# A change to a kernel

A Trainium2 kernel in Tile for eight cores. Each change is traced through the code before it is run; then its result is given, and at the end why.

## The inputs

From the reference program:

~~~python
kernel_name = 'mk_xattn_ffn_d1_seqx_r8_f3c8b1'
~~~

The reference program's inputs, by name, type and shape, before any split over the cores:

~~~text
x: bfloat16 [64, 64, 256]
ctx_2048: bfloat16 [64, 64, 256]
L0_xattn_Wq: bfloat16 [64, 64]
L0_xattn_bq: bfloat16 [64]
L0_xattn_Wk: bfloat16 [64, 64]
L0_xattn_bk: bfloat16 [64]
L0_xattn_Wv: bfloat16 [64, 64]
L0_xattn_bv: bfloat16 [64]
L0_xattn_Wo: bfloat16 [64, 64]
L0_xattn_bo: bfloat16 [64]
L0_ffn_Wr: bfloat16 [16, 256]
L0_ffn_bias: bfloat16 [16]
L0_ffn_Wg: bfloat16 [16, 256, 128]
L0_ffn_Wu: bfloat16 [16, 256, 128]
L0_ffn_Wd: bfloat16 [16, 128, 256]
L0_ffn_sWg: bfloat16 [256, 128]
L0_ffn_sWu: bfloat16 [256, 128]
L0_ffn_sWd: bfloat16 [128, 256]
~~~

## The kernel

This version passes the check below.

~~~python
import math
import ml_dtypes
import numpy as np
import concourse.bass as bass
import concourse.tile as tile
from concourse import mybir
_N_CORES = 8
BF = mybir.dt.bfloat16
F32 = mybir.dt.float32
U32 = mybir.dt.uint32
ACT = mybir.ActivationFunctionType
ALU = mybir.AluOpType
E = 16
def input_shard_spec():
    ax = ("core_a", "core_b", "hbm")
    return {"x": (ax, None, None), "ctx_2048": (ax, None, None)}
def _consts():
    bf = ml_dtypes.bfloat16
    pq = np.zeros((64, 256), np.float32)
    pk = np.zeros((64, 256), np.float32)
    for h in range(8):
        for r in range(32):
            col = h * 32 + r
            ch = r % 8
            for m, rot in ((pq, r >= 16), (pk, (r // 8) % 2 == 1)):
                if not rot:
                    m[h * 8 + ch, col] = 1.0
                elif ch < 4:
                    m[h * 8 + ch + 4, col] = -1.0
                else:
                    m[h * 8 + ch - 4, col] = 1.0
    cb = np.zeros((128, 640), np.float32)
    cb[:64, 0:256] = pq
    cb[:64, 256:512] = pk
    cb[:, 512:640] = np.eye(128)
    inv = (1.0 / 10000.0 ** (np.arange(0, 8, 2, dtype=np.float32) / 8)).astype(np.float32)
    t = np.arange(256, dtype=np.float32)
    ct = np.zeros((128, 512 + 16), np.float32)
    for p in range(128):
        r = p % 32
        f = (t * inv[r % 4]).astype(np.float32)
        ct[p, 0:256] = np.sin(f) if r >= 16 else np.cos(f)
        ct[p, 256:512] = np.sin(f) if (r // 8) % 2 else np.cos(f)
    ct[:, 512:528] = np.arange(16)
    return cb.astype(bf), ct
def kernel(tc: tile.TileContext, ins: dict, outs: list) -> None:
    nc = tc.nc
    out = outs[0]
    x, ctx = ins["x"], ins["ctx_2048"]
    g_ = lambda n: ins["L0_ffn_" + n]
    a_ = lambda n: ins["L0_xattn_" + n]
    cb_np, ct_np = _consts()
    cb_d = nc.inline_tensor(cb_np, name="k_cb")
    ct_d = nc.inline_tensor(ct_np, name="k_ct")
    PS = bass.MemoryType.PSUM
    with (
        tc.tile_pool(name="cst", bufs=1) as cst,
        tc.tile_pool(name="wk", bufs=2) as wk,
        tc.tile_pool(name="psS", bufs=2, space=PS) as psS,
        tc.tile_pool(name="psW", bufs=2, space=PS) as psW,
        tc.tile_pool(name="psV", bufs=1, space=PS) as psV,
        tc.tile_pool(name="psY", bufs=1, space=PS) as psY,
    ):
        xs = cst.tile([128, 4, 256], BF, name="xs")
        nc.sync.dma_start(out=xs[:], in_=x.rearrange("(q two) c t -> (two c) q t", two=2))
        cs = cst.tile([128, 4, 256], BF, name="cs")
        nc.scalar.dma_start(out=cs[:], in_=ctx.rearrange("(q two) c t -> (two c) q t", two=2))
        cb = cst.tile([128, 640], BF, name="cb")
        nc.gpsimd.dma_start(out=cb[:], in_=cb_d[:, :])
        w4 = cst.tile([64, 4, 2, 64], BF, name="w4")
        for i, (n, eng) in enumerate((("Wq", nc.sync), ("Wk", nc.scalar), ("Wv", nc.sync), ("Wo", nc.scalar))):
            eng.dma_start(out=w4[:, i, 0, :], in_=a_(n)[:, :])
        ct = cst.tile([128, 528], F32, name="ct")
        nc.gpsimd.dma_start(out=ct[:], in_=ct_d[:, :])
        bqk = cst.tile([64, 2], BF, name="bqk")
        bvo = cst.tile([128, 2], BF, name="bvo")
        with nc.allow_non_contiguous_dma(reason="small bias columns"):
            nc.sync.dma_start(out=bqk[:, 0:1], in_=a_("bq")[:].unsqueeze(1))
            nc.scalar.dma_start(out=bqk[:, 1:2], in_=a_("bk")[:].unsqueeze(1))
            for hf in range(2):
                nc.gpsimd.dma_start(out=bvo[64 * hf : 64 * hf + 64, 0:1], in_=a_("bv")[:].unsqueeze(1))
                nc.gpsimd.dma_start(out=bvo[64 * hf : 64 * hf + 64, 1:2], in_=a_("bo")[:].unsqueeze(1))
        wr = cst.tile([16, 256], BF, name="wr")
        nc.sync.dma_start(out=wr[:], in_=g_("Wr")[:, :])
        rb = cst.tile([128, 16], BF, name="rb")
        nc.sync.dma_start(out=rb[:], in_=g_("bias")[:].unsqueeze(0).to_broadcast((128, 16)))
        wg = cst.tile([128, 17, 2, 128], BF, name="wg")
        wu = cst.tile([128, 17, 2, 128], BF, name="wu")
        wd = cst.tile([128, 17, 256], BF, name="wd")
        for t_, n in ((wg, "Wg"), (wu, "Wu")):
            nc.sync.dma_start(out=t_[:, 16, :, :], in_=g_("s" + n).rearrange("(k p) i -> p k i", p=128))
        nc.sync.dma_start(out=wd[:, 16, :], in_=g_("sWd")[:, :])
        for e0 in (0, 8):
            for t_, n in ((wg, "Wg"), (wu, "Wu")):
                nc.sync.dma_start(
                    out=t_[:, e0 : e0 + 8, :, :],
                    in_=g_(n)[e0 : e0 + 8].rearrange("e (k p) i -> p e k i", p=128),
                )
            nc.sync.dma_start(out=wd[:, e0 : e0 + 8, :], in_=g_("Wd")[e0 : e0 + 8].rearrange("e i h -> i e h"))
        ident = cb[:, 512:640]
        nc.vector.tensor_copy(w4[:, :, 1, :], w4[:, :, 0, :])
        wqk = cst.tile([128, 2, 256], BF, name="wqk")
        for i in range(2):
            ps = psW.tile([128, 512], F32, name="wps", tag="w")
            nc.tensor.matmul(
                ps[:, :256], w4[:, i, :, :].rearrange("p a b -> p (a b)"), cb[:64, i * 256 : (i + 1) * 256], start=True, stop=True
            )
            nc.vector.tensor_copy(wqk[:, i, :], ps[:, :256])
        bexp = cst.tile([128, 4], F32, name="bexp")
        ps = psW.tile([128, 512], F32, name="wps", tag="w")
        for i in range(2):
            for gq in range(2):
                c0 = i * 2 + gq
                nc.tensor.matmul(
                    ps[:, c0 : c0 + 1],
                    cb[:64, i * 256 + gq * 128 : i * 256 + gq * 128 + 128],
                    bqk[:, i : i + 1],
                    start=True,
                    stop=True,
                )
        nc.vector.tensor_copy(bexp[:], ps[:, 0:4])
        wvo = cst.tile([128, 2, 128], BF, name="wvo")
        nc.vector.memset(wvo[:], 0.0)
        ps = psW.tile([128, 512], F32, name="wps", tag="w")
        for i in range(2):
            nc.tensor.matmul(
                ps[:, i * 64 : i * 64 + 64], w4[:, 2 + i, :, :].rearrange("p a b -> p (a b)"), ident[:64, :64], start=True, stop=True
            )
        for hf in range(2):
            sl = slice(64 * hf, 64 * hf + 64)
            nc.vector.tensor_copy(wvo[sl, :, sl], ps[sl, 0:128].rearrange("p (i c) -> p i c", i=2))
        ps = psW.tile([128, 512], F32, name="wps", tag="w")
        nc.tensor.matmul(ps[:, 0:1], wvo[:, 1, :], bvo[:, 0:1], start=True, stop=True)
        boe = cst.tile([128, 1], F32, name="boe")
        nc.vector.tensor_tensor(boe[:], ps[:, 0:1], bvo[:, 1:2], ALU.add)
        wrT = cst.tile([128, 2, 16], BF, name="wrT")
        psb = psW.tile([128, 1024], BF, name="wpsb", tag="w")
        for k in range(2):
            nc.tensor.transpose(psb[:, k * 16 : k * 16 + 16], wr[:, k * 128 : k * 128 + 128], ident[:16, :16])
        nc.vector.tensor_copy(wrT[:], psb[:, 0:32].rearrange("p (k e) -> p k e", k=2))
        powc = cst.tile([128, 4], F32, name="powc")
        nc.gpsimd.memset(powc[:], -0.5)
        xn = cst.tile([128, 4, 256], BF, name="xn")
        for q in range(4):
            st = wk.tile([128, 6], F32, name="st1", bufs=4)
            mv = wk.tile([128, 2], F32, name="mv1", bufs=4)
            rs = wk.tile([128, 2], F32, name="rs1", bufs=4)
            nc.vector.bn_stats(st[:], xs[:, q, :])
            nc.vector.bn_aggr(mv[:], st[:])
            nc.gpsimd.tensor_scalar_add(rs[:, 1:2], mv[:, 1:2], 1e-5)
            nc.gpsimd.tensor_tensor(rs[:, 0:1], rs[:, 1:2], powc[:, 0:1], ALU.pow)
            nc.vector.tensor_scalar(xn[:, q, :], xs[:, q, :], mv[:, 0:1], rs[:, 0:1], ALU.subtract, ALU.mult)
        va = cst.tile([128, 8, 2, 8, 9], BF, name="va")
        nc.gpsimd.memset(va[:, :, :, :, 8:9], 1.0)
        def v_proj(q):
            ps = psW.tile([128, 512], F32, name="wps", tag="w")
            for sh in range(2):
                nc.tensor.matmul(
                    ps[:, sh * 128 : sh * 128 + 128], cs[:, q, sh * 128 : sh * 128 + 128], wvo[:, 0, :], start=True, stop=True
                )
            for b in range(2):
                nc.vector.tensor_copy(
                    va[:, 2 * q + b, :, :, 0:8],
                    ps[:, 0:256].rearrange("p (sh b h c) -> p sh b h c", sh=2, b=2, h=8)[:, :, b],
                )
        def qk_proj(b):
            q, pb = b // 2, 64 * (b % 2)
            res = []
            for i, src in ((0, xn), (1, cs)):
                ps = psW.tile([128, 512], F32, name="wps", tag="w")
                d = wk.tile([128, 2, 256], BF, name="qe" if i == 0 else "ke", bufs=3)
                for gq in range(2):
                    nc.tensor.matmul(
                        ps[:, gq * 256 : gq * 256 + 256],
                        wqk[pb : pb + 64, i, gq * 128 : gq * 128 + 128],
                        src[pb : pb + 64, q, :],
                        start=True,
                        stop=True,
                    )
                for gq in range(2):
                    nc.vector.scalar_tensor_tensor(
                        d[:, gq, :],
                        ps[:, gq * 256 : gq * 256 + 256],
                        bexp[:, 2 * i + gq : 2 * i + gq + 1],
                        ct[:, i * 256 : i * 256 + 256],
                        ALU.add,
                        ALU.mult,
                    )
                res.append(d)
            return res
        def attention(b, qe, ke, att):
            pv = psV.tile([128, 2, 8, 9], F32, name="pv")
            for hp in range(4):
                gq, j0 = hp // 2, 2 * (hp % 2)
                s = psS.tile([128, 2, 2, 256], F32, name="s", tag="s")
                for sh in range(2):
                    for jj in range(2):
                        r = slice(32 * (j0 + jj), 32 * (j0 + jj) + 32)
                        nc.tensor.matmul(
                            s[:, jj, sh, :], ke[r, gq, sh * 128 : sh * 128 + 128], qe[r, gq, :], start=True, stop=True
                        )
                p = wk.tile([128, 2, 2, 256], BF, name="p", bufs=3)
                nc.scalar.activation(p[:], s[:], ACT.Exp, scale=1.0 / math.sqrt(8.0))
                for jj in range(2):
                    h = 2 * hp + jj
                    for th in range(2):
                        for sh in range(2):
                            nc.tensor.matmul(
                                pv[:, th, h, :],
                                p[:, jj, sh, th * 128 : th * 128 + 128],
                                va[:, b, sh, h, :],
                                start=(sh == 0),
                                stop=(sh == 1),
                            )
            rec = wk.tile([128, 2, 8, 1], F32, name="rec")
            nc.vector.reciprocal(rec[:], pv[:, :, :, 8:9])
            nc.vector.tensor_tensor(
                att[:, :, b % 2, :].rearrange("p th (h c) -> p th h c", h=8),
                pv[:, :, :, 0:8],
                rec[:].to_broadcast((128, 2, 8, 8)),
                ALU.mult,
            )
        def post_attn(q, att, x1, hT, wts):
            psb = psW.tile([128, 1024], BF, name="wpsb", tag="w")
            for th in range(2):
                nc.tensor.transpose(
                    psb[:, th * 128 : th * 128 + 128], att[:, th, :, :].rearrange("p b o -> p (b o)"), ident
                )
            attT = wk.tile([128, 256], BF, name="attT")
            nc.vector.tensor_copy(attT[:], psb[:, 0:256])
            ps = psW.tile([128, 512], F32, name="wps", tag="w")
            nc.tensor.matmul(ps[:, 0:256], wvo[:, 1, :], attT[:], start=True, stop=True)
            c = q % 2
            xr = x1[:, c, :]
            nc.vector.scalar_tensor_tensor(xr, ps[:, 0:256], boe[:, 0:1], xs[:, q, :], ALU.add, ALU.add)
            st = wk.tile([128, 6], F32, name="st2")
            mv = wk.tile([128, 2], F32, name="mv2")
            rs = wk.tile([128, 2], F32, name="rs2")
            nc.vector.bn_stats(st[:], xr)
            nc.vector.bn_aggr(mv[:], st[:])
            nc.gpsimd.tensor_scalar_add(rs[:, 1:2], mv[:, 1:2], 1e-5)
            nc.gpsimd.tensor_tensor(rs[:, 0:1], rs[:, 1:2], powc[:, 0:1], ALU.pow)
            hn = wk.tile([128, 256], F32, name="hn")
            hl = wk.tile([128, 2, 256], BF, name="hl")
            nc.vector.tensor_scalar(hn[:], xr, mv[:, 0:1], rs[:, 0:1], ALU.subtract, ALU.mult)
            nc.vector.tensor_copy(hl[:, 0, :], hn[:])
            nc.gpsimd.tensor_tensor(hl[:, 1, :], hn[:], hl[:, 0, :], ALU.subtract)
            psb = psW.tile([128, 1024], BF, name="wpsb", tag="w")
            for l in range(2):
                for k in range(2):
                    nc.tensor.transpose(
                        psb[:, (2 * l + k) * 128 : (2 * l + k) * 128 + 128], hl[:, l, k * 128 : k * 128 + 128], ident
                    )
            hlo = wk.tile([128, 2, 128], BF, name="hlo")
            ts = slice(c * 128, c * 128 + 128)
            nc.vector.tensor_copy(hT[:, :, ts], psb[:, 0:256].rearrange("p (k t) -> p k t", k=2))
            nc.vector.tensor_copy(hlo[:], psb[:, 256:512].rearrange("p (k t) -> p k t", k=2))
            ps = psW.tile([128, 512], F32, name="wps", tag="w")
            for k in range(2):
                nc.tensor.matmul(ps[:, 0:16], hT[:, k, ts], wrT[:, k, :], start=(k == 0), stop=False)
            for k in range(2):
                nc.tensor.matmul(ps[:, 0:16], hlo[:, k, :], wrT[:, k, :], start=False, stop=(k == 1))
            lg = wk.tile([128, 16], F32, name="lg")
            nc.vector.tensor_tensor(lg[:], ps[:, 0:16], rb[:], ALU.add)
            m8 = wk.tile([128, 8], F32, name="m8")
            i8 = wk.tile([128, 8], U32, name="i8")
            i8f = wk.tile([128, 2], F32, name="i8f")
            sm = wk.tile([128, 8], F32, name="sm")
            ex = wk.tile([128, 16], F32, name="ex")
            mk = wk.tile([128, 2, 16], F32, name="mk")
            wt = wk.tile([128, 16], BF, name="wt")
            nc.vector.max(m8[:], lg[:])
            nc.vector.max_index(i8[:], m8[:], lg[:])
            nc.vector.tensor_scalar(sm[:, 0:1], m8[:, 0:1], -1.0, None, ALU.mult)
            nc.vector.tensor_copy(i8f[:], i8[:, 0:2])
            nc.scalar.activation(ex[:], lg[:], ACT.Exp, bias=sm[:, 0:1], accum_out=sm[:, 1:2])
            nc.scalar.activation(sm[:, 2:3], m8[:, 1:2], ACT.Exp, bias=sm[:, 0:1])
            nc.vector.tensor_scalar(mk[:, 0, :], ct[:, 512:528], i8f[:, 0:1], None, ALU.is_equal)
            nc.vector.scalar_tensor_tensor(mk[:, 1, :], ct[:, 512:528], i8f[:, 1:2], mk[:, 0, :], ALU.is_equal, ALU.add)
            nc.vector.scalar_tensor_tensor(sm[:, 3:4], sm[:, 1:2], 1e-9, sm[:, 2:3], ALU.mult, ALU.add)
            nc.vector.tensor_scalar(sm[:, 4:5], sm[:, 3:4], 1.0, 2.0, ALU.add, ALU.mult)
            nc.vector.reciprocal(sm[:, 5:6], sm[:, 4:5])
            nc.vector.scalar_tensor_tensor(wt[:], ex[:], sm[:, 5:6], mk[:, 1, :], ALU.mult, ALU.mult)
            psb = psW.tile([128, 1024], BF, name="wpsb", tag="w")
            nc.tensor.transpose(psb[:16, 0:128], wt[:], ident)
            nc.vector.tensor_copy(wts[:, ts], psb[:16, 0:128])
        def ffn(hf, hT, wb, x1, pool, per):
            y = psY.tile([128, 2, 256], F32, name="y")
            order = [16] + list(range(16))
            groups = [order[0:1]] + [order[i : i + per] for i in range(1, 17, per)]
            for gi, es in enumerate(groups):
                n = len(es)
                if per == 1:
                    gt = psW.tile([128, 512], F32, name="wps", tag="w")
                    gu = gt[:].rearrange("p (a w t) -> p a w t", a=1, w=2)
                else:
                    gt = psS.tile([128, 2, 2, 256], F32, name="s", tag="s")
                    gu = gt[:, 0:n]
                for a, e in enumerate(es):
                    for w, wt_ in ((0, wg), (1, wu)):
                        for k in range(2):
                            nc.tensor.matmul(gu[:, a, w, :], wt_[:, e, k, :], hT[:, k, :], start=(k == 0), stop=(k == 1))
                th = wk.tile([128, per, 256], F32, name=f"th{per}", bufs=3)
                av = wk.tile([128, per, 256], F32, name=f"av{per}", bufs=3)
                bv_ = wk.tile([128, per, 256], BF, name=f"bv{per}", bufs=4)
                nc.scalar.activation(th[:, 0:n], gu[:, :, 0, :], ACT.Tanh, scale=0.5)
                nc.vector.scalar_tensor_tensor(av[:, 0:n], th[:, 0:n], 1.0, gu[:, :, 0, :], ALU.add, ALU.mult)
                if es[0] == 16:
                    nc.vector.scalar_tensor_tensor(bv_[:, 0:n], av[:, 0:n], 0.5, gu[:, :, 1, :], ALU.mult, ALU.mult)
                    cv = bv_
                else:
                    nc.vector.tensor_tensor(bv_[:, 0:n], av[:, 0:n], gu[:, :, 1, :], ALU.mult)
                    cv = wk.tile([128, per, 256], BF, name=f"cv{per}", bufs=4)
                    eng = nc.gpsimd if gi % 2 == 0 else nc.vector
                    eng.tensor_tensor(cv[:, 0:n], bv_[:, 0:n], wb[:, es[0] : es[0] + n, :], ALU.mult)
                for a, e in enumerate(es):
                    for c in range(2):
                        nc.tensor.matmul(
                            y[:, c, :],
                            cv[:, a, c * 128 : c * 128 + 128],
                            wd[:, e, :],
                            start=(gi == 0 and c == 0),
                            stop=(gi == len(groups) - 1 and a == n - 1),
                            skip_group_check=True,
                        )
            mine = wk.tile([128, 2, 256], BF, name="mine")
            nc.vector.tensor_tensor(mine[:], y[:], x1[:], ALU.add)
            return mine
        every = [cst.tile([128, 8, 512], BF, name=f"every{h}") for h in range(2)]
        def gather(hf, mine):
            with tc.collective(replica_groups=[list(range(8))], shared_outs=[every[hf][:]], sems=1) as cc:
                (recv,) = cc.sems
                inc = cc.remote_dma_broadcast_einops(
                    every[hf][:], mine[:].rearrange("p c t -> p (c t)"), remote_sem=recv, repeat="R p f -> S p R f"
                )
                cc.wait_inc(recv, inc, acquire=[every[hf][:]])
            ov = out.rearrange("(r s two) c t -> s (two c) r t", s=4, two=2)
            for c in range(2):
                eng = nc.sync
                eng.dma_start(out=ov[2 * hf + c], in_=every[hf][:, :, c * 256 : c * 256 + 256])
        for hf in range(2):
            x1 = cst.tile([128, 2, 256], F32, name=f"x1_{hf}")
            hT = cst.tile([128, 2, 256], BF, name=f"hT_{hf}")
            wts = cst.tile([16, 256], BF, name=f"wts_{hf}")
            wb = cst.tile([128, 16, 256], BF, name=f"wb_{hf}")
            for q in (2 * hf, 2 * hf + 1):
                att = wk.tile([128, 2, 2, 64], BF, name="att")
                v_proj(q)
                for b in (2 * q, 2 * q + 1):
                    qe, ke = qk_proj(b)
                    attention(b, qe, ke, att)
                post_attn(q, att, x1, hT, wts)
            scr = nc.dram_tensor(f"k_scr{hf}", [16, 256], BF)
            nc.sync.dma_start(out=scr[:, :], in_=wts[:])
            nc.sync.dma_start(out=wb[:], in_=scr[:, :].unsqueeze(0).to_broadcast((128, 16, 256)))
            mine = ffn(hf, hT, wb, x1, None, 1 if hf == 0 else 2)
            gather(hf, mine)
~~~

## The check

Each version is built for the chip and then run in the instruction-level simulator with its race detector on. The run must end, and the outputs must be finite and agree with the reference within bounds. A version can fail by a data race, a semaphore race, a deadlock, NaN or inf, wrong values, a read of memory that it has not written, or a refusal by the build. The simulator fills memory that was never written with NaN and refuses most reads of bytes that still belong to an earlier tile. Tile gives a tile its slot at its first write; tiles of one tag take their slots in the order in which the code first writes them, while other ready work may be reordered; a deadlock over slots is found when the kernel is built.

## Change 1, to the kernel above

~~~diff
--- before.py
+++ after.py
@@ -16,31 +16,25 @@
     return {"x": (ax, None, None), "ctx_2048": (ax, None, None)}
 def _consts():
     bf = ml_dtypes.bfloat16
-    pq = np.zeros((64, 256), np.float32)
-    pk = np.zeros((64, 256), np.float32)
+    cb = np.zeros((128, 384), np.float32)
     for h in range(8):
-        for r in range(32):
-            col = h * 32 + r
-            ch = r % 8
-            for m, rot in ((pq, r >= 16), (pk, (r // 8) % 2 == 1)):
-                if not rot:
-                    m[h * 8 + ch, col] = 1.0
-                elif ch < 4:
-                    m[h * 8 + ch + 4, col] = -1.0
+        g, j = h // 4, h % 4
+        for ch in range(8):
+            col = g * 32 + ch * 4 + j
+            for d in (0, 64):
+                cb[h * 8 + ch, col + d] = 1.0
+                if ch < 4:
+                    cb[h * 8 + ch + 4, 128 + col + d] = -1.0
                 else:
-                    m[h * 8 + ch - 4, col] = 1.0
-    cb = np.zeros((128, 640), np.float32)
-    cb[:64, 0:256] = pq
-    cb[:64, 256:512] = pk
-    cb[:, 512:640] = np.eye(128)
+                    cb[h * 8 + ch - 4, 128 + col + d] = 1.0
+    cb[:, 256:384] = np.eye(128)
     inv = (1.0 / 10000.0 ** (np.arange(0, 8, 2, dtype=np.float32) / 8)).astype(np.float32)
     t = np.arange(256, dtype=np.float32)
     ct = np.zeros((128, 512 + 16), np.float32)
     for p in range(128):
-        r = p % 32
-        f = (t * inv[r % 4]).astype(np.float32)
-        ct[p, 0:256] = np.sin(f) if r >= 16 else np.cos(f)
-        ct[p, 256:512] = np.sin(f) if (r // 8) % 2 else np.cos(f)
+        f = (t * inv[((p % 32) // 4) % 4]).astype(np.float32)
+        ct[p, 0:256] = np.cos(f)
+        ct[p, 256:512] = np.sin(f)
     ct[:, 512:528] = np.arange(16)
     return cb.astype(bf), ct
 def kernel(tc: tile.TileContext, ins: dict, outs: list) -> None:
@@ -61,99 +55,122 @@
         tc.tile_pool(name="psV", bufs=1, space=PS) as psV,
         tc.tile_pool(name="psY", bufs=1, space=PS) as psY,
     ):
+        wtile = lambda: psW.tile([128, 512], F32, name="wps", tag="w")
+        wtileb = lambda: psW.tile([128, 1024], BF, name="wpsb", tag="w")
         xs = cst.tile([128, 4, 256], BF, name="xs")
         nc.sync.dma_start(out=xs[:], in_=x.rearrange("(q two) c t -> (two c) q t", two=2))
+        cb = cst.tile([128, 384], BF, name="cb")
+        nc.scalar.dma_start(out=cb[:], in_=cb_d[:, :])
+        w4 = cst.tile([64, 4, 2, 64], BF, name="w4")
+        nc.sync.dma_start(out=w4[:, 1, 0, :], in_=a_("Wk")[:, :])
         cs = cst.tile([128, 4, 256], BF, name="cs")
         nc.scalar.dma_start(out=cs[:], in_=ctx.rearrange("(q two) c t -> (two c) q t", two=2))
-        cb = cst.tile([128, 640], BF, name="cb")
-        nc.gpsimd.dma_start(out=cb[:], in_=cb_d[:, :])
-        w4 = cst.tile([64, 4, 2, 64], BF, name="w4")
-        for i, (n, eng) in enumerate((("Wq", nc.sync), ("Wk", nc.scalar), ("Wv", nc.sync), ("Wo", nc.scalar))):
-            eng.dma_start(out=w4[:, i, 0, :], in_=a_(n)[:, :])
+        nc.sync.dma_start(out=w4[:, 0, 0, :], in_=a_("Wq")[:, :])
+        nc.sync.dma_start(out=w4[:, 2, 0, :], in_=a_("Wv")[:, :])
         ct = cst.tile([128, 528], F32, name="ct")
         nc.gpsimd.dma_start(out=ct[:], in_=ct_d[:, :])
         bqk = cst.tile([64, 2], BF, name="bqk")
         bvo = cst.tile([128, 2], BF, name="bvo")
+        dmy = cst.tile([128, 2], F32, name="dmy")
         with nc.allow_non_contiguous_dma(reason="small bias columns"):
-            nc.sync.dma_start(out=bqk[:, 0:1], in_=a_("bq")[:].unsqueeze(1))
-            nc.scalar.dma_start(out=bqk[:, 1:2], in_=a_("bk")[:].unsqueeze(1))
+            nc.gpsimd.dma_start(out=bqk[:, 0:1], in_=a_("bq")[:].unsqueeze(1))
+            nc.gpsimd.dma_start(out=bqk[:, 1:2], in_=a_("bk")[:].unsqueeze(1))
+            nc.sync.dma_start(out=w4[:, 3, 0, :], in_=a_("Wo")[:, :])
             for hf in range(2):
-                nc.gpsimd.dma_start(out=bvo[64 * hf : 64 * hf + 64, 0:1], in_=a_("bv")[:].unsqueeze(1))
-                nc.gpsimd.dma_start(out=bvo[64 * hf : 64 * hf + 64, 1:2], in_=a_("bo")[:].unsqueeze(1))
+                nc.sync.dma_start(out=bvo[64 * hf : 64 * hf + 64, 0:1], in_=a_("bv")[:].unsqueeze(1))
+                nc.sync.dma_start(out=bvo[64 * hf : 64 * hf + 64, 1:2], in_=a_("bo")[:].unsqueeze(1))
+        nc.vector.memset(dmy[:], 0.0)
+        nc.scalar.activation(dmy[:, 0:1], dmy[:, 1:2], ACT.Exp)
         wr = cst.tile([16, 256], BF, name="wr")
-        nc.sync.dma_start(out=wr[:], in_=g_("Wr")[:, :])
         rb = cst.tile([128, 16], BF, name="rb")
-        nc.sync.dma_start(out=rb[:], in_=g_("bias")[:].unsqueeze(0).to_broadcast((128, 16)))
         wg = cst.tile([128, 17, 2, 128], BF, name="wg")
         wu = cst.tile([128, 17, 2, 128], BF, name="wu")
         wd = cst.tile([128, 17, 256], BF, name="wd")
-        for t_, n in ((wg, "Wg"), (wu, "Wu")):
-            nc.sync.dma_start(out=t_[:, 16, :, :], in_=g_("s" + n).rearrange("(k p) i -> p k i", p=128))
-        nc.sync.dma_start(out=wd[:, 16, :], in_=g_("sWd")[:, :])
-        for e0 in (0, 8):
+        def late_loads():
+            nc.sync.dma_start(out=wr[:], in_=g_("Wr")[:, :])
+            nc.sync.dma_start(out=rb[:], in_=g_("bias")[:].unsqueeze(0).to_broadcast((128, 16)))
             for t_, n in ((wg, "Wg"), (wu, "Wu")):
-                nc.sync.dma_start(
-                    out=t_[:, e0 : e0 + 8, :, :],
-                    in_=g_(n)[e0 : e0 + 8].rearrange("e (k p) i -> p e k i", p=128),
-                )
-            nc.sync.dma_start(out=wd[:, e0 : e0 + 8, :], in_=g_("Wd")[e0 : e0 + 8].rearrange("e i h -> i e h"))
-        ident = cb[:, 512:640]
-        nc.vector.tensor_copy(w4[:, :, 1, :], w4[:, :, 0, :])
-        wqk = cst.tile([128, 2, 256], BF, name="wqk")
-        for i in range(2):
-            ps = psW.tile([128, 512], F32, name="wps", tag="w")
-            nc.tensor.matmul(
-                ps[:, :256], w4[:, i, :, :].rearrange("p a b -> p (a b)"), cb[:64, i * 256 : (i + 1) * 256], start=True, stop=True
-            )
-            nc.vector.tensor_copy(wqk[:, i, :], ps[:, :256])
-        bexp = cst.tile([128, 4], F32, name="bexp")
-        ps = psW.tile([128, 512], F32, name="wps", tag="w")
-        for i in range(2):
-            for gq in range(2):
-                c0 = i * 2 + gq
-                nc.tensor.matmul(
-                    ps[:, c0 : c0 + 1],
-                    cb[:64, i * 256 + gq * 128 : i * 256 + gq * 128 + 128],
-                    bqk[:, i : i + 1],
-                    start=True,
-                    stop=True,
-                )
-        nc.vector.tensor_copy(bexp[:], ps[:, 0:4])
+                nc.sync.dma_start(out=t_[:, 16, :, :], in_=g_("s" + n).rearrange("(k p) i -> p k i", p=128))
+            nc.sync.dma_start(out=wd[:, 16, :], in_=g_("sWd")[:, :])
+            for e0 in (0, 8):
+                for t_, n in ((wg, "Wg"), (wu, "Wu")):
+                    nc.sync.dma_start(
+                        out=t_[:, e0 : e0 + 8, :, :],
+                        in_=g_(n)[e0 : e0 + 8].rearrange("e (k p) i -> p e k i", p=128),
+                    )
+                nc.sync.dma_start(out=wd[:, e0 : e0 + 8, :], in_=g_("Wd")[e0 : e0 + 8].rearrange("e i h -> i e h"))
+        ident = cb[:, 256:384]
+        wbd = cst.tile([128, 2, 2, 128], BF, name="wbd")
+        nc.gpsimd.memset(wbd[:], 0.0)
+        km = [cst.tile([128, 4, 256], BF, name=f"km{q}") for q in range(4)]
+        for q in range(4):
+            nc.gpsimd.memset(km[q][:], 0.0)
+        va = cst.tile([128, 8, 2, 8, 9], BF, name="va")
+        nc.gpsimd.memset(va[:, :, :, :, 8:9], 1.0)
+        powc = cst.tile([128, 4], F32, name="powc")
+        nc.gpsimd.memset(powc[:], -0.5)
         wvo = cst.tile([128, 2, 128], BF, name="wvo")
         nc.vector.memset(wvo[:], 0.0)
-        ps = psW.tile([128, 512], F32, name="wps", tag="w")
-        for i in range(2):
+        bexp = cst.tile([128, 4], F32, name="bexp")
+        def prep_qk(i):
+            nc.vector.tensor_copy(w4[:, i, 1, :], w4[:, i, 0, :])
+            ps = wtile()
             nc.tensor.matmul(
-                ps[:, i * 64 : i * 64 + 64], w4[:, 2 + i, :, :].rearrange("p a b -> p (a b)"), ident[:64, :64], start=True, stop=True
+                ps[:, :128],
+                w4[:, i, :, :].rearrange("p a b -> p (a b)"),
+                cb[:64, 0:256].rearrange("p (r d o) -> p r d o", r=2, d=2)[:, :, 0, :],
+                start=True,
+                stop=True,
             )
-        for hf in range(2):
-            sl = slice(64 * hf, 64 * hf + 64)
-            nc.vector.tensor_copy(wvo[sl, :, sl], ps[sl, 0:128].rearrange("p (i c) -> p i c", i=2))
-        ps = psW.tile([128, 512], F32, name="wps", tag="w")
-        nc.tensor.matmul(ps[:, 0:1], wvo[:, 1, :], bvo[:, 0:1], start=True, stop=True)
+            for hf in range(2):
+                sl = slice(64 * hf, 64 * hf + 64)
+                nc.vector.tensor_copy(wbd[sl, i, :, sl], ps[sl, 0:128].rearrange("p (r o) -> p r o", r=2))
+        def prep_bias():
+            ps = wtile()
+            for i in range(2):
+                for r in range(2):
+                    c0 = i * 2 + r
+                    nc.tensor.matmul(
+                        ps[:, c0 : c0 + 1], cb[:64, r * 128 : r * 128 + 128], bqk[:, i : i + 1], start=True, stop=True
+                    )
+            nc.vector.tensor_copy(bexp[:], ps[:, 0:4])
+        def prep_vo(i):
+            nc.vector.tensor_copy(w4[:, 2 + i, 1, :], w4[:, 2 + i, 0, :])
+            ps = wtile()
+            nc.tensor.matmul(
+                ps[:, 0:64], w4[:, 2 + i, :, :].rearrange("p a b -> p (a b)"), ident[:64, :64], start=True, stop=True
+            )
+            for hf in range(2):
+                sl = slice(64 * hf, 64 * hf + 64)
+                nc.vector.tensor_copy(wvo[sl, i, sl], ps[sl, 0:64])
         boe = cst.tile([128, 1], F32, name="boe")
-        nc.vector.tensor_tensor(boe[:], ps[:, 0:1], bvo[:, 1:2], ALU.add)
         wrT = cst.tile([128, 2, 16], BF, name="wrT")
-        psb = psW.tile([128, 1024], BF, name="wpsb", tag="w")
-        for k in range(2):
-            nc.tensor.transpose(psb[:, k * 16 : k * 16 + 16], wr[:, k * 128 : k * 128 + 128], ident[:16, :16])
-        nc.vector.tensor_copy(wrT[:], psb[:, 0:32].rearrange("p (k e) -> p k e", k=2))
-        powc = cst.tile([128, 4], F32, name="powc")
-        nc.gpsimd.memset(powc[:], -0.5)
+        def prep_late():
+            prep_vo(1)
+            ps = wtile()
+            nc.tensor.matmul(ps[:, 0:1], wvo[:, 1, :], bvo[:, 0:1], start=True, stop=True)
+            nc.vector.tensor_tensor(boe[:], ps[:, 0:1], bvo[:, 1:2], ALU.add)
+            psb = wtileb()
+            for k in range(2):
+                nc.tensor.transpose(psb[:, k * 16 : k * 16 + 16], wr[:, k * 128 : k * 128 + 128], ident[:16, :16])
+            nc.vector.tensor_copy(wrT[:], psb[:, 0:32].rearrange("p (k e) -> p k e", k=2))
         xn = cst.tile([128, 4, 256], BF, name="xn")
-        for q in range(4):
-            st = wk.tile([128, 6], F32, name="st1", bufs=4)
-            mv = wk.tile([128, 2], F32, name="mv1", bufs=4)
-            rs = wk.tile([128, 2], F32, name="rs1", bufs=4)
-            nc.vector.bn_stats(st[:], xs[:, q, :])
-            nc.vector.bn_aggr(mv[:], st[:])
-            nc.gpsimd.tensor_scalar_add(rs[:, 1:2], mv[:, 1:2], 1e-5)
-            nc.gpsimd.tensor_tensor(rs[:, 0:1], rs[:, 1:2], powc[:, 0:1], ALU.pow)
-            nc.vector.tensor_scalar(xn[:, q, :], xs[:, q, :], mv[:, 0:1], rs[:, 0:1], ALU.subtract, ALU.mult)
-        va = cst.tile([128, 8, 2, 8, 9], BF, name="va")
-        nc.gpsimd.memset(va[:, :, :, :, 8:9], 1.0)
+        mv1 = cst.tile([128, 4, 2], F32, name="mv1")
+        rs1 = cst.tile([128, 2, 4], F32, name="rs1")
+        def ln1(qs):
+            q0, n = qs[0], len(qs)
+            for q in qs:
+                st = wk.tile([128, 6], F32, name="st1", bufs=4)
+                nc.vector.bn_stats(st[:], xs[:, q, :])
+                nc.vector.bn_aggr(mv1[:, q, :], st[:])
+            nc.vector.tensor_scalar(rs1[:, 0, q0 : q0 + n], mv1[:, q0 : q0 + n, 1], 1e-5, None, ALU.add)
+            nc.gpsimd.tensor_tensor(rs1[:, 1, q0 : q0 + n], rs1[:, 0, q0 : q0 + n], powc[:, 0:n], ALU.pow)
+            for q in qs:
+                nc.vector.tensor_scalar(
+                    xn[:, q, :], xs[:, q, :], mv1[:, q, 0:1], rs1[:, 1, q : q + 1], ALU.subtract, ALU.mult
+                )
         def v_proj(q):
-            ps = psW.tile([128, 512], F32, name="wps", tag="w")
+            ps = wtile()
             for sh in range(2):
                 nc.tensor.matmul(
                     ps[:, sh * 128 : sh * 128 + 128], cs[:, q, sh * 128 : sh * 128 + 128], wvo[:, 0, :], start=True, stop=True
@@ -163,55 +180,64 @@
                     va[:, 2 * q + b, :, :, 0:8],
                     ps[:, 0:256].rearrange("p (sh b h c) -> p sh b h c", sh=2, b=2, h=8)[:, :, b],
                 )
-        def qk_proj(b):
-            q, pb = b // 2, 64 * (b % 2)
-            res = []
-            for i, src in ((0, xn), (1, cs)):
-                ps = psW.tile([128, 512], F32, name="wps", tag="w")
-                d = wk.tile([128, 2, 256], BF, name="qe" if i == 0 else "ke", bufs=3)
-                for gq in range(2):
+        qd = [cst.tile([128, 256], BF, name=f"qd{q}") for q in range(4)]
+        def qk_proj(q, i):
+            src = (xn, cs)[i]
+            ps = wtile()
+            for r in range(2):
+                nc.tensor.matmul(
+                    ps[:, r * 256 : r * 256 + 256], wbd[:, i, r, :], src[:, q, :], start=True, stop=True
+                )
+            tmp = wk.tile([128, 2, 256], F32, name="rot", bufs=3)
+            for r in range(2):
+                nc.vector.scalar_tensor_tensor(
+                    tmp[:, r, :],
+                    ps[:, r * 256 : r * 256 + 256],
+                    bexp[:, 2 * i + r : 2 * i + r + 1],
+                    ct[:, r * 256 : r * 256 + 256],
+                    ALU.add,
+                    ALU.mult,
+                )
+            eng = nc.vector if q == 0 else nc.gpsimd
+            if i == 0:
+                eng.tensor_tensor(qd[q][:], tmp[:, 0, :], tmp[:, 1, :], ALU.add)
+            else:
+                kd = wk.tile([128, 256], BF, name="kd", bufs=2)
+                eng.tensor_tensor(kd[:], tmp[:, 0, :], tmp[:, 1, :], ALU.add)
+                for j in range(4):
+                    nc.sync.dma_start(out=km[q][j::4, j, :], in_=kd[j::4, :])
+        pvs = {}
+        def scores(u):
+            b, j = u // 4, u % 4
+            q = b // 2
+            s = psS.tile([128, 2, 2, 256], F32, name="s", tag="s")
+            for sh in range(2):
+                for g in range(2):
+                    r = slice(32 * (2 * (b % 2) + g), 32 * (2 * (b % 2) + g) + 32)
                     nc.tensor.matmul(
-                        ps[:, gq * 256 : gq * 256 + 256],
-                        wqk[pb : pb + 64, i, gq * 128 : gq * 128 + 128],
-                        src[pb : pb + 64, q, :],
-                        start=True,
-                        stop=True,
+                        s[:, g, sh, :], km[q][r, j, sh * 128 : sh * 128 + 128], qd[q][r, :], start=True, stop=True
                     )
-                for gq in range(2):
-                    nc.vector.scalar_tensor_tensor(
-                        d[:, gq, :],
-                        ps[:, gq * 256 : gq * 256 + 256],
-                        bexp[:, 2 * i + gq : 2 * i + gq + 1],
-                        ct[:, i * 256 : i * 256 + 256],
-                        ALU.add,
-                        ALU.mult,
-                    )
-                res.append(d)
-            return res
-        def attention(b, qe, ke, att):
-            pv = psV.tile([128, 2, 8, 9], F32, name="pv")
-            for hp in range(4):
-                gq, j0 = hp // 2, 2 * (hp % 2)
-                s = psS.tile([128, 2, 2, 256], F32, name="s", tag="s")
-                for sh in range(2):
-                    for jj in range(2):
-                        r = slice(32 * (j0 + jj), 32 * (j0 + jj) + 32)
+            p = wk.tile([128, 2, 2, 256], BF, name="p", bufs=3)
+            nc.scalar.activation(p[:], s[:], ACT.Exp, scale=1.0 / math.sqrt(8.0))
+            return p
+        def pvmm(u, p):
+            b, j = u // 4, u % 4
+            if j == 0:
+                pvs[b] = psV.tile([128, 2, 8, 9], F32, name="pv")
+            pv = pvs[b]
+            for g in range(2):
+                h = 4 * g + j
+                for th in range(2):
+                    for sh in range(2):
                         nc.tensor.matmul(
-                            s[:, jj, sh, :], ke[r, gq, sh * 128 : sh * 128 + 128], qe[r, gq, :], start=True, stop=True
+                            pv[:, th, h, :],
+                            p[:, g, sh, th * 128 : th * 128 + 128],
+                            va[:, b, sh, h, :],
+                            start=(sh == 0),
+                            stop=(sh == 1),
                         )
-                p = wk.tile([128, 2, 2, 256], BF, name="p", bufs=3)
-                nc.scalar.activation(p[:], s[:], ACT.Exp, scale=1.0 / math.sqrt(8.0))
-                for jj in range(2):
-                    h = 2 * hp + jj
-                    for th in range(2):
-                        for sh in range(2):
-                            nc.tensor.matmul(
-                                pv[:, th, h, :],
-                                p[:, jj, sh, th * 128 : th * 128 + 128],
-                                va[:, b, sh, h, :],
-                                start=(sh == 0),
-                                stop=(sh == 1),
-                            )
+        def norm(b, att):
+            pv = pvs.pop(b)
             rec = wk.tile([128, 2, 8, 1], F32, name="rec")
             nc.vector.reciprocal(rec[:], pv[:, :, :, 8:9])
             nc.vector.tensor_tensor(
@@ -221,45 +247,54 @@
                 ALU.mult,
             )
         def post_attn(q, att, x1, hT, wts):
-            psb = psW.tile([128, 1024], BF, name="wpsb", tag="w")
+            yield
+            psb = wtileb()
             for th in range(2):
                 nc.tensor.transpose(
                     psb[:, th * 128 : th * 128 + 128], att[:, th, :, :].rearrange("p b o -> p (b o)"), ident
                 )
+            yield
             attT = wk.tile([128, 256], BF, name="attT")
             nc.vector.tensor_copy(attT[:], psb[:, 0:256])
-            ps = psW.tile([128, 512], F32, name="wps", tag="w")
+            ps = wtile()
             nc.tensor.matmul(ps[:, 0:256], wvo[:, 1, :], attT[:], start=True, stop=True)
             c = q % 2
             xr = x1[:, c, :]
+            yield
             nc.vector.scalar_tensor_tensor(xr, ps[:, 0:256], boe[:, 0:1], xs[:, q, :], ALU.add, ALU.add)
             st = wk.tile([128, 6], F32, name="st2")
             mv = wk.tile([128, 2], F32, name="mv2")
             rs = wk.tile([128, 2], F32, name="rs2")
             nc.vector.bn_stats(st[:], xr)
             nc.vector.bn_aggr(mv[:], st[:])
-            nc.gpsimd.tensor_scalar_add(rs[:, 1:2], mv[:, 1:2], 1e-5)
+            yield
+            nc.vector.tensor_scalar(rs[:, 1:2], mv[:, 1:2], 1e-5, None, ALU.add)
             nc.gpsimd.tensor_tensor(rs[:, 0:1], rs[:, 1:2], powc[:, 0:1], ALU.pow)
+            yield
             hn = wk.tile([128, 256], F32, name="hn")
             hl = wk.tile([128, 2, 256], BF, name="hl")
             nc.vector.tensor_scalar(hn[:], xr, mv[:, 0:1], rs[:, 0:1], ALU.subtract, ALU.mult)
             nc.vector.tensor_copy(hl[:, 0, :], hn[:])
+            yield
             nc.gpsimd.tensor_tensor(hl[:, 1, :], hn[:], hl[:, 0, :], ALU.subtract)
-            psb = psW.tile([128, 1024], BF, name="wpsb", tag="w")
+            yield
+            psb = wtileb()
             for l in range(2):
                 for k in range(2):
                     nc.tensor.transpose(
                         psb[:, (2 * l + k) * 128 : (2 * l + k) * 128 + 128], hl[:, l, k * 128 : k * 128 + 128], ident
                     )
+            yield
             hlo = wk.tile([128, 2, 128], BF, name="hlo")
             ts = slice(c * 128, c * 128 + 128)
             nc.vector.tensor_copy(hT[:, :, ts], psb[:, 0:256].rearrange("p (k t) -> p k t", k=2))
             nc.vector.tensor_copy(hlo[:], psb[:, 256:512].rearrange("p (k t) -> p k t", k=2))
-            ps = psW.tile([128, 512], F32, name="wps", tag="w")
+            ps = wtile()
             for k in range(2):
                 nc.tensor.matmul(ps[:, 0:16], hT[:, k, ts], wrT[:, k, :], start=(k == 0), stop=False)
             for k in range(2):
                 nc.tensor.matmul(ps[:, 0:16], hlo[:, k, :], wrT[:, k, :], start=False, stop=(k == 1))
+            yield
             lg = wk.tile([128, 16], F32, name="lg")
             nc.vector.tensor_tensor(lg[:], ps[:, 0:16], rb[:], ALU.add)
             m8 = wk.tile([128, 8], F32, name="m8")
@@ -273,46 +308,65 @@
             nc.vector.max_index(i8[:], m8[:], lg[:])
             nc.vector.tensor_scalar(sm[:, 0:1], m8[:, 0:1], -1.0, None, ALU.mult)
             nc.vector.tensor_copy(i8f[:], i8[:, 0:2])
+            yield
             nc.scalar.activation(ex[:], lg[:], ACT.Exp, bias=sm[:, 0:1], accum_out=sm[:, 1:2])
             nc.scalar.activation(sm[:, 2:3], m8[:, 1:2], ACT.Exp, bias=sm[:, 0:1])
             nc.vector.tensor_scalar(mk[:, 0, :], ct[:, 512:528], i8f[:, 0:1], None, ALU.is_equal)
             nc.vector.scalar_tensor_tensor(mk[:, 1, :], ct[:, 512:528], i8f[:, 1:2], mk[:, 0, :], ALU.is_equal, ALU.add)
             nc.vector.scalar_tensor_tensor(sm[:, 3:4], sm[:, 1:2], 1e-9, sm[:, 2:3], ALU.mult, ALU.add)
-            nc.vector.tensor_scalar(sm[:, 4:5], sm[:, 3:4], 1.0, 2.0, ALU.add, ALU.mult)
+            nc.vector.tensor_scalar(sm[:, 4:5], sm[:, 3:4], 1.0, None, ALU.add)
+            yield
             nc.vector.reciprocal(sm[:, 5:6], sm[:, 4:5])
             nc.vector.scalar_tensor_tensor(wt[:], ex[:], sm[:, 5:6], mk[:, 1, :], ALU.mult, ALU.mult)
-            psb = psW.tile([128, 1024], BF, name="wpsb", tag="w")
+            yield
+            psb = wtileb()
             nc.tensor.transpose(psb[:16, 0:128], wt[:], ident)
             nc.vector.tensor_copy(wts[:, ts], psb[:16, 0:128])
-        def ffn(hf, hT, wb, x1, pool, per):
+        def ffn(hf, hT, wb, x1, early):
             y = psY.tile([128, 2, 256], F32, name="y")
             order = [16] + list(range(16))
-            groups = [order[0:1]] + [order[i : i + per] for i in range(1, 17, per)]
+            n_early = 9
+            groups = [[e] for e in order[:n_early]] if early else [order[0:1]]
+            i = sum(len(g) for g in groups)
+            groups += [order[k : k + 2] for k in range(i, 17, 2)]
             for gi, es in enumerate(groups):
                 n = len(es)
-                if per == 1:
-                    gt = psW.tile([128, 512], F32, name="wps", tag="w")
+                if early and gi < n_early:
+                    gt = wtile()
                     gu = gt[:].rearrange("p (a w t) -> p a w t", a=1, w=2)
+                    silu = False
                 else:
                     gt = psS.tile([128, 2, 2, 256], F32, name="s", tag="s")
                     gu = gt[:, 0:n]
+                    silu = True
                 for a, e in enumerate(es):
                     for w, wt_ in ((0, wg), (1, wu)):
                         for k in range(2):
                             nc.tensor.matmul(gu[:, a, w, :], wt_[:, e, k, :], hT[:, k, :], start=(k == 0), stop=(k == 1))
-                th = wk.tile([128, per, 256], F32, name=f"th{per}", bufs=3)
-                av = wk.tile([128, per, 256], F32, name=f"av{per}", bufs=3)
-                bv_ = wk.tile([128, per, 256], BF, name=f"bv{per}", bufs=4)
-                nc.scalar.activation(th[:, 0:n], gu[:, :, 0, :], ACT.Tanh, scale=0.5)
-                nc.vector.scalar_tensor_tensor(av[:, 0:n], th[:, 0:n], 1.0, gu[:, :, 0, :], ALU.add, ALU.mult)
+                av = wk.tile([128, 2, 256], F32, name="av", bufs=3)
+                bv_ = wk.tile([128, 2, 256], BF, name="bv", bufs=4)
+                if silu:
+                    nc.scalar.activation(av[:, 0:n], gu[:, :, 0, :], ACT.Silu)
+                else:
+                    th = wk.tile([128, 1, 256], F32, name="th", bufs=3)
+                    nc.scalar.activation(th[:, 0:n], gu[:, :, 0, :], ACT.Tanh, scale=0.5)
+                    yield
+                    nc.vector.scalar_tensor_tensor(av[:, 0:n], th[:, 0:n], 1.0, gu[:, :, 0, :], ALU.add, ALU.mult)
                 if es[0] == 16:
-                    nc.vector.scalar_tensor_tensor(bv_[:, 0:n], av[:, 0:n], 0.5, gu[:, :, 1, :], ALU.mult, ALU.mult)
+                    if silu:
+                        nc.vector.tensor_tensor(bv_[:, 0:n], av[:, 0:n], gu[:, :, 1, :], ALU.mult)
+                    else:
+                        nc.vector.scalar_tensor_tensor(bv_[:, 0:n], av[:, 0:n], 0.5, gu[:, :, 1, :], ALU.mult, ALU.mult)
                     cv = bv_
                 else:
-                    nc.vector.tensor_tensor(bv_[:, 0:n], av[:, 0:n], gu[:, :, 1, :], ALU.mult)
-                    cv = wk.tile([128, per, 256], BF, name=f"cv{per}", bufs=4)
-                    eng = nc.gpsimd if gi % 2 == 0 else nc.vector
+                    if silu:
+                        nc.vector.tensor_tensor(bv_[:, 0:n], av[:, 0:n], gu[:, :, 1, :], ALU.mult)
+                    else:
+                        nc.vector.scalar_tensor_tensor(bv_[:, 0:n], av[:, 0:n], 0.5, gu[:, :, 1, :], ALU.mult, ALU.mult)
+                    cv = wk.tile([128, 2, 256], BF, name="cv", bufs=4)
+                    eng = nc.gpsimd if not silu else nc.vector
                     eng.tensor_tensor(cv[:, 0:n], bv_[:, 0:n], wb[:, es[0] : es[0] + n, :], ALU.mult)
+                yield
                 for a, e in enumerate(es):
                     for c in range(2):
                         nc.tensor.matmul(
@@ -323,9 +377,10 @@
                             stop=(gi == len(groups) - 1 and a == n - 1),
                             skip_group_check=True,
                         )
+                yield
             mine = wk.tile([128, 2, 256], BF, name="mine")
             nc.vector.tensor_tensor(mine[:], y[:], x1[:], ALU.add)
-            return mine
+            gather(hf, mine)
         every = [cst.tile([128, 8, 512], BF, name=f"every{h}") for h in range(2)]
         def gather(hf, mine):
             with tc.collective(replica_groups=[list(range(8))], shared_outs=[every[hf][:]], sems=1) as cc:
@@ -338,20 +393,95 @@
             for c in range(2):
                 eng = nc.sync
                 eng.dma_start(out=ov[2 * hf + c], in_=every[hf][:, :, c * 256 : c * 256 + 256])
+        st_ = []
         for hf in range(2):
-            x1 = cst.tile([128, 2, 256], F32, name=f"x1_{hf}")
-            hT = cst.tile([128, 2, 256], BF, name=f"hT_{hf}")
-            wts = cst.tile([16, 256], BF, name=f"wts_{hf}")
-            wb = cst.tile([128, 16, 256], BF, name=f"wb_{hf}")
-            for q in (2 * hf, 2 * hf + 1):
-                att = wk.tile([128, 2, 2, 64], BF, name="att")
-                v_proj(q)
-                for b in (2 * q, 2 * q + 1):
-                    qe, ke = qk_proj(b)
-                    attention(b, qe, ke, att)
-                post_attn(q, att, x1, hT, wts)
-            scr = nc.dram_tensor(f"k_scr{hf}", [16, 256], BF)
-            nc.sync.dma_start(out=scr[:, :], in_=wts[:])
-            nc.sync.dma_start(out=wb[:], in_=scr[:, :].unsqueeze(0).to_broadcast((128, 16, 256)))
-            mine = ffn(hf, hT, wb, x1, None, 1 if hf == 0 else 2)
-            gather(hf, mine)
+            st_.append(
+                dict(
+                    x1=cst.tile([128, 2, 256], F32, name=f"x1_{hf}"),
+                    hT=cst.tile([128, 2, 256], BF, name=f"hT_{hf}"),
+                    wts=cst.tile([16, 256], BF, name=f"wts_{hf}"),
+                    wb=cst.tile([128, 16, 256], BF, name=f"wb_{hf}"),
+                )
+            )
+        def post(q, att):
+            d = st_[q // 2]
+            yield from post_attn(q, att, d["x1"], d["hT"], d["wts"])
+            if q % 2 == 1:
+                scr = nc.dram_tensor(f"k_scr{q // 2}", [16, 256], BF)
+                nc.sync.dma_start(out=scr[:, :], in_=d["wts"][:])
+                nc.sync.dma_start(out=d["wb"][:], in_=scr[:, :].unsqueeze(0).to_broadcast((128, 16, 256)))
+        def ffn_run(hf, early):
+            d = st_[hf]
+            yield from ffn(hf, d["hT"], d["wb"], d["x1"], early)
+        def pair_prep(q):
+            yield
+            v_proj(q)
+            yield
+            qk_proj(q, 1)
+            yield
+            yield
+            qk_proj(q, 0)
+        bg = []
+        def advance(n):
+            for _ in range(n):
+                while bg:
+                    try:
+                        next(bg[0])
+                        break
+                    except StopIteration:
+                        bg.pop(0)
+        def drain_():
+            while bg:
+                advance(1)
+        prep_qk(1)
+        prep_bias()
+        qk_proj(0, 1)
+        ln1([0])
+        prep_qk(0)
+        qk_proj(0, 0)
+        prep_vo(0)
+        v_proj(0)
+        ln1([1, 2, 3])
+        late_loads()
+        atts = {}
+        prev = None
+        for u in range(32):
+            b = u // 4
+            p = scores(u)
+            if u == 1:
+                prep_late()
+            if u % 8 == 2 and u < 24:
+                bg.append(pair_prep(u // 8 + 1))
+            if prev is not None:
+                pu, pp = prev
+                pvmm(pu, pp)
+                if pu % 4 == 3:
+                    pb = pu // 4
+                    if pb % 2 == 0:
+                        atts[pb // 2] = wk.tile([128, 2, 2, 64], BF, name="att")
+                    norm(pb, atts[pb // 2])
+                    if pb % 2 == 1:
+                        bg.append(post(pb // 2, atts[pb // 2]))
+                        if pb == 3:
+                            bg.append(ffn_run(0, True))
+            prev = (u, p)
+            advance(3)
+        pvmm(*prev)
+        norm(7, atts[3])
+        bg.append(post(3, atts[3]))
+        g0, g1 = (bg[0], bg[1]) if len(bg) == 2 else (None, bg[0])
+        if g0 is not None:
+            done = False
+            while not done:
+                done = True
+                for g in (g1, g0):
+                    try:
+                        next(g)
+                        done = False
+                    except StopIteration:
+                        pass
+        else:
+            drain_()
+        bg.clear()
+        bg.append(ffn_run(1, False))
+        drain_()
~~~

### Trace

1. The diff, in its order.
   - `_consts`: `cb` shrinks to 384 columns, with a new row order `g*32 + ch*4 + j`. `ct` becomes plain cos and sin.
   - Loads: new order and queues. `dmy` is added, and the FFN loads move into `late_loads`.
   - `wbd`, `km[q]`, `qd[q]`, `mv1`, `rs1` are new `cst` tiles. `wqk` and the `qe`/`ke` tiles go.
   - `prep_qk`, `prep_bias`, `prep_vo`, `prep_late`, `ln1` replace the straight setup. They use tag `w` in `psW`.
   - `qk_proj(q, i)` works on a pair of batches. It writes `qd[q]`, or `kd` and then `km[q]` by four DMAs.
   - `scores`, `pvmm`, `norm` replace `attention` (tags `s`, `pv`, `p`).
   - `post_attn` and `ffn` become generators. Part of the FFN uses `ACT.Silu`, and the factor 2 in `sm[:, 4:5]` goes.
   - The main loop becomes 32 units `u`, with a list `bg` of generators moved on by `advance(3)`.

2. Row order. For `col = g*32 + ch*4 + j`, p % 32 = ch*4 + j, so `((p % 32) // 4) % 4` is ch % 4, the frequency of that channel. The second half of `cb` holds -1 for ch < 4 and +1 otherwise, so x·cos + rot·sin forms in `tmp` and its sum. `d in (0, 64)` doubles the columns, so `bexp` gets both batch halves. The layout is consistent.

3. Does `km` select one head? `km[q][j::4, j, :]` takes the rows of `kd` with p % 4 = j, and the rest stay at the memset zero. A 32-row contraction for group g then keeps only the 8 channels of head 4g+j, matching `h = 4 * g + j` in `pvmm`. The stepped partitions are in dim 0 of a DMA, where the Trainium skill (DMA: Bandwidth & Descriptors) has the DGE take the partition from. Overlap with the memset is a tracked write after write.

4. PSUM. `s` is [128,2,2,256] fp32, 4096 bytes or two banks. `g` picks the bank, so the two row tiles of a unit write different banks. Totals: `psS` 2×2, `psW` 2, `psV` 1, `psY` 1, which makes 8 banks. In `pv` each group runs sh 0 then sh 1 before the next opens, so a later `start` clears bits of finished groups only. That is safe by the Trainium skill's PSUM page.

5. FFN scale. Before, experts left out 0.5 and `sm[:, 4:5]` doubled. Now the tanh path has 0.5, the Silu path needs none, and `sm[:, 4:5]` is 1 + the sum. These agree. Silu is among the ScalarE functions the Trainium skill lists.

6. Setup order before the loop. `prep_qk(1)`, `prep_bias`, `qk_proj(0, 1)`, `ln1([0])`, `prep_qk(0)`, `qk_proj(0, 0)`, `prep_vo(0)`, `v_proj(0)`: each reads only what stands written above it. This gives `km[0]`, `qd[0]` and `va` for batches 0 and 1. `prep_late` at u = 1 reads `wr`, already loaded by `late_loads`.

7. Who writes `qd[1]`, `qd[2]`, `qd[3]`? Only `qk_proj(q, 0)` inside `pair_prep(q)`, appended at u = 2, 10, 18. `scores(u)` with q = u // 8 reads them from u = 8, 16, 24. So is each generator advanced far enough in time? `advance(n)` calls `next(bg[0])` n times and goes to the next entry only after `StopIteration`, so the list is strictly first in, first out.

8. First trip, q = 1. At u = 2 `bg` holds `pair_prep(1)` alone. It has 4 yields, and the fifth `next` runs `qk_proj(1, 0)`. u = 2 gives 3 nexts and u = 3 the other 2. `qd[1]` stands well before `scores(8)`.

9. Middle trip, q = 2. At u = 8, `prev` is unit 7, so pb = 1 and `post(0)` is appended. `post_attn` has 12 yields: 13 nexts. u = 8 to 11 take 12. `pair_prep(2)` was appended at u = 10 behind it. At u = 12 the thirteenth ends `post(0)`, and the same call goes on into `pair_prep(2)`: 3 nexts there, the last 2 at u = 13. `qd[2]` precedes `scores(16)`.

10. Last trip, q = 3. At u = 16, pb = 3, so the code appends `post(1, ...)` and then, by `if pb == 3: bg.append(ffn_run(0, True))`, the early FFN. At u = 18, `pair_prep(3)` is appended third. `post(1)` uses u = 16 to 19 and ends in the first call of u = 20. FFN 0 then gets 3 nexts at each of u = 20, 21, 22, 23, which is 12.

11. How long is FFN 0? `n_early = 9` single groups have three yields each (after Tanh, after `cv`, after the y matmuls): 27. The 8 remaining experts make 4 Silu groups with two yields: 8. That is 35 yields, 36 nexts. After u = 23 it stands at 12, so `pair_prep(3)` has had no `next` at all.

12. At u = 24 the code emits `scores(24)`: b = 6, q = 3, reading `km[q][r, j, ...]` and `qd[q][r, :]`. `km[3]` holds the memset zeros, but nothing has written `qd[3]`. Could dependency tracking save it? The writer is emitted later in the program, so it would be a write after this read, never a producer for it. `va[:, 6..7, :, :, 0:8]` is in the same state for `pvmm(24)`, since `v_proj(3)` is in the same generator; only its ones column is written.

13. Does `pair_prep(3)` get in before the loop ends? FFN 0 takes all 36 nexts of u = 20 to 31 and its `StopIteration` comes in the last call of u = 31, which then makes the first, empty step of `pair_prep(3)`. Every score of units 24 to 31 is thus emitted before `qk_proj(3, 0)`. The tail then finds `pair_prep(3)`, `post(2)` and `post(3)` in `bg`, three entries, so the two-way interleave is not taken and `drain_()` runs.

14. Weighing. Steps 2 to 6 find no fault in layout, banks or scale. Steps 10 to 13 give a certain fault on every schedule: a matmul reads the never-written `qd[3]`. If the read went through, NaN times the zeros of `km[3]` would give NaN, but the unwritten read comes first. The forecast is failure by a read of memory never written; NaN or a build refusal of the same read are the lesser possibilities.

Verdict before the run: it reads memory that it has not written, or goes out of bounds (chance of passing: 4 in 100).

### Result

The version read memory that it had not written, or went out of bounds.

~~~text
concourse.bass_interp.WorkerFailure: Worker process crashed during simulation: 1 (exit code 1), 2 (exit code 1), 3 (exit code 1), 4 (exit code 1), 5 (exit code 1), 6 (exit code 1), 7 (exit code 1), 8 (exit code 1)
Worker 1 raised RuntimeError: Attempt to read data for sbuf tensor qd3_166 (id: 36) accessed memory that's uninitialized
(The other workers' errors are in this exception's `raised`, and on stderr.)
~~~

## Trying a fix

Steps 10 to 12 found it: the message's `qd3_166` (id 36) is `qd[3]`, read by `scores(24)` while `pair_prep(3)` waits behind `ffn_run(0, True)`. The change's `bg.append(pair_prep(...))` must become an insertion at the front, which also gets `v_proj(3)` emitted in time.

~~~diff
--- before.py
+++ after.py
@@ -452,5 +452,5 @@
                 prep_late()
             if u % 8 == 2 and u < 24:
-                bg.append(pair_prep(u // 8 + 1))
+                bg.insert(0, pair_prep(u // 8 + 1))
             if prev is not None:
                 pu, pp = prev
~~~

Each `pair_prep` now ends within two units, so `qd[3]`, `km[3]` and the last `va` slices are emitted by u = 19. At u = 10 and 18 the displaced `post` has had six steps and holds no `psW` tile unread, so no slot cycle arises. FFN 0 has had 32 of its 36 steps when the loop ends, and `drain_()` keeps the order. A wrong value or race later in the run could still have been hidden; that risk is modest. Chance of passing: 87 in 100.

The patched version passed the check.

The run confirms that the front insertion cures the read of `qd[3]`; the patched version was not run on a chip. It keeps the change, and it puts the writers of `qd[3]` before their readers in the program, so that Tile can order the reads after the writes. The last four steps of FFN 0 leave the loop for `drain_()`. There `bg` still holds three entries, so the branch for `len(bg) == 2` stays unused and the run says nothing about it.

## Why change 1 failed

Rule, from the code and the run's refusal: a read must have a writer emitted earlier, because Tile's tracking cannot supply one from later in the program. Before the change, straight code protected these lines: `v_proj(q)` and `qk_proj(b)` stood before `attention(b, ...)`.

A chip would be harmed: batches 6 and 7 would use the zeros of `km[3]` and unwritten `qd[3]` and `va` values. Not run.

The trace in hindsight. The forecast was right, by the real cause; steps 10 to 13 decided it, and their counts hold on a recount. One detail is false: step 1 counts `ln1` among the functions that use tag `w` in `psW`, but `ln1` takes only `st1` from `wk`; nothing turned on it. The result settles step 14's doubt between NaN, a build refusal and an unwritten read: the build passed and the read was refused. Step 12's second fault, `va` for batches 6 and 7 unwritten, shares the generator; the patched version lacks it, since `v_proj(3)` is emitted at u = 18.

To carry over. When straight code is cut into generators fed from one first-in, first-out list, count the yields ahead of each producer and compare the trip of its last step with the trip of its first consumer, for every producer and not only the first.
